# Four-layer transformer decoder with mixed attention and feed-forward steps

A Trainium2 kernel in Tile, and a series of changes to it. Each change is traced through the code, then its result is given.

The kernel keeps 8192 tokens resident as sixteen 512-token tiles `X[c]` and runs twelve steps over them, each a list of Python closures called slots. `staged` and `spread` turn per-chunk generators into slots, `mha` builds its slots from a plan, and the loops at the end play one slot of every active step per pass; a step joins when the step before it has at most `lead` slots left. Matmuls write `psA` (two slots of two banks) and `psB` (four one-bank slots), VectorE and ScalarE evacuate them, GpSimd takes elementwise side work, and DMA moves weights and DRAM buffers. Most scratch tiles share tag `"w"` with 11 slots. Data order follows the order in which the code is traced: each read is tied to the writes traced before it, and a later write waits for earlier reads.

## The inputs

The reference program's inputs, by name, type and shape:

~~~text
x: float32 [128, 64, 128]
ctx_1024: float32 [128, 64, 128]
mask_BxS2_ik0: int32 [128, 64]
mask_Bx1xSxS2_bk0: bool [128, 1, 64, 64]
L0_attn_gate_w: float32 [128, 8]
L0_attn_gate_b: float32 [8]
L0_attn_w1: float32 [8, 128, 512]
L0_attn_b1: float32 [8, 512]
L0_attn_w2: float32 [8, 512, 128]
L0_attn_b2: float32 [8, 128]
L0_xattn_Wq: float32 [128, 128]
L0_xattn_bq: float32 [128]
L0_xattn_Wk: float32 [128, 128]
L0_xattn_bk: float32 [128]
L0_xattn_Wv: float32 [128, 128]
L0_xattn_bv: float32 [128]
L0_ffn_W1: float32 [512, 128]
L0_ffn_b1: float32 [512]
L0_ffn_W2: float32 [128, 512]
L0_ffn_b2: float32 [128]
L1_attn_Wq: float32 [128, 128]
L1_attn_Wk: float32 [128, 128]
L1_attn_Wv: float32 [128, 128]
L1_attn_Wo: float32 [128, 128]
L1_attn_lambda_q1: float32 [8]
L1_attn_lambda_k1: float32 [8]
L1_attn_lambda_q2: float32 [8]
L1_attn_lambda_k2: float32 [8]
L1_xattn_W_q: float32 [128, 128]
L1_xattn_W_k: float32 [128, 128]
L1_xattn_W_v: float32 [128, 128]
L1_xattn_b_v: float32 [128]
L1_xattn_W_o: float32 [128, 128]
L1_xattn_b_o: float32 [128]
L1_ffn_router_w: float32 [32, 128]
L1_ffn_router_b: float32 [32]
L1_ffn_weights1: float32 [32, 128, 32]
L1_ffn_bias1: float32 [32, 32]
L1_ffn_weights2: float32 [32, 32, 128]
L1_ffn_bias2: float32 [32, 128]
L2_attn_Wq: float32 [128, 128]
L2_attn_Wk: float32 [64, 128]
L2_attn_Wv: float32 [64, 128]
L2_attn_Wo: float32 [128, 128]
L2_attn_bo: float32 [128]
L2_xattn_q_w: float32 [128, 128]
L2_xattn_q_b: float32 [128]
L2_xattn_k_w: float32 [128, 128]
L2_xattn_k_b: float32 [128]
L2_xattn_v_w: float32 [128, 128]
L2_xattn_v_b: float32 [128]
L2_ffn_dw_kernel: float32 [128, 1, 3]
L2_ffn_dw_bias: float32 [128]
L2_ffn_pw_w: float32 [128, 128]
L2_ffn_pw_b: float32 [128]
L2_ffn_router_w: float32 [8, 128]
L2_ffn_router_b: float32 [8]
L2_ffn_expert_w: float32 [8, 128, 128]
L2_ffn_expert_b: float32 [8, 128]
L2_ffn_out_w: float32 [128, 128]
L2_ffn_out_b: float32 [128]
L2_ffn_norm_w: float32 [128]
L2_ffn_ff_down_w: float32 [32, 128]
L2_ffn_ff_down_b: float32 [32]
L2_ffn_ff_up_w: float32 [128, 32]
L2_ffn_ff_up_b: float32 [128]
L3_attn_W_qkva: float32 [384, 128]
L3_attn_gamma: float32 [128]
L3_xattn_Wq: float32 [128, 128]
L3_xattn_bq: float32 [128]
L3_xattn_Wk: float32 [128, 128]
L3_xattn_bk: float32 [128]
L3_xattn_Wv: float32 [128, 128]
L3_xattn_bv: float32 [128]
L3_xattn_Wo: float32 [128, 128]
L3_xattn_bo: float32 [128]
L3_ffn_wg: float32 [128, 8]
L3_ffn_W1: float32 [8, 128, 512]
L3_ffn_b1: float32 [8, 512]
L3_ffn_W2: float32 [8, 512, 128]
L3_ffn_b2: float32 [8, 128]
~~~

## The kernel

This version passes the check below. Parts that the changes do not touch are left out, as marked.

~~~python
import math
from contextlib import ExitStack
import numpy as np
import concourse.bass as bass
import concourse.tile as tile
from concourse import mybir
from concourse.masks import make_identity
from concourse._compat import with_exitstack
F32 = mybir.dt.float32
F16 = mybir.dt.float16
BF16 = mybir.dt.bfloat16
I32 = mybir.dt.int32
U8 = mybir.dt.uint8
AF = mybir.ActivationFunctionType
ALU = mybir.AluOpType
AX = mybir.AxisListType
PSUM = bass.MemoryType.PSUM
DRAM = bass.MemoryType.DRAM
P = 128
B, S, D = 128, 64, 128
NTOK = B * S
TPC = 4
CT = TPC * P
BPC = CT // S
NC = NTOK // CT
H, HD = 16, 8
FF, FK = 512, 4
E8, E32 = 8, 32
CAP = int(NTOK / E8 * 1.25) + 1
RT = 11
RP = -(-CAP // RT)
RCAP = RT * RP
GT = 256
NG = 2 * NTOK // GT + E8 - 1
XW = D + 1
NOWHERE = float(2**16)
EW = FF + FK * D + FK + D
LAMBDA_INIT = 0.8 - 0.6 * math.exp(-0.3 * 1)
LN_EPS = 1e-5
NEG = -1e30
SELBIG = float(2.0**100)
RSQRT_SEED = 1597463007.0
SPACES = {
    "big": (8 * 512, 3), "qx": (8 * CT // 2, 3), "vx": (BPC * 8 * 34 + 32, 2), "e": (1024, 2),
    "wts": (11 * P, 2), "tab": (1024, 2), "qk": (2 * CT, 2), "w": (BPC * (S + 2), 11), "t": (256, 4),
}
OWN = {"t1": "t", "t2": "t", "h": "big"}
NBUF = 3
ENDING = 6
LAG = 3
LAYER_WEIGHTS = ["l0x", "l0f", "l1a", "l1x", "l1f", "l2a", "l2x", "l2f", "l3a", "l3x"]
BIAS, PARTS, SHIFT = 0, 64, 112
KEEP_Q, KEEP_K = 128.0, -32768.0
SHIFT_K = 256.0
_PERM = np.array([(2 * n + i) * HD + d for i in range(2) for d in range(HD) for n in range(H // 2)])
def _rope_tables():
# ... lines 57 to 65 left out
    rows = [np.tile(t.T, (H, 1))[_PERM] for t in (c * sc, s * sc, c * (1.0 / sc), s * (1.0 / sc))]
    return np.stack(rows, 1).astype(f32)
def _constants():
# ... lines 69 to 80 left out
    eye = np.tile(np.eye(S, dtype=f32), (1, BPC))
# ... lines 82 to 104 left out
_SMALL = {}
# ... lines 106 to 109 left out
def _square(w):
    return w.reshape(P, -1, P)
def _tall(w):
    return w.reshape(-1, P, P).transpose(1, 0, 2)
def _heads(ws):
    q, k, v, *o = ws
    return [_square(w) for w in (_packed(q), _packed(k), _halves(v), *o)]
def _halves(w):
    return w.reshape(P, 8, 2, HD).transpose(0, 2, 1, 3).reshape(P, P)
def _expert_rows(w1, b1, w2, b2):
    parts = [w1, w2.reshape(E8, FK, P, D).transpose(0, 2, 1, 3).reshape(E8, P, FK * D), b1.reshape(E8, FK, P).transpose(0, 2, 1)]
    return np.concatenate([*parts, np.broadcast_to(b2[:, None], (E8, P, D))], 2).reshape(E8 * P, EW)
def _packed(w):
    return w.reshape(*w.shape[:-1], 8, 2, HD).transpose(*range(w.ndim - 1), w.ndim, w.ndim + 1, w.ndim - 1).reshape(w.shape)
_WEIGHTS = {
# ... lines 125 to 148 left out
_NBLOCKS = {"l0x": 1, "l0f": 8, "l1a": 6, "l1x": 2, "l1f": 8, "l2a": 4, "l2x": 1, "l2f": 11, "l3a": 3, "l3x": 2}
_COLS = [
# ... lines 151 to 171 left out
_ROWS = [
# ... lines 173 to 186 left out
_ROW_WIDTH = {"gateb": 8, "l1frb": 32, "l2frb": 8, "lam": 32}
def _spans(names_widths):
    at, o = {}, 0
    for n, w in names_widths:
        at[n] = (o, o + w)
        o += w
    return at, o
_COL_AT, _NCOL = _spans([(n, w) for n, w, _ in _COLS])
_ROW_AT, _NROW = _spans([(n, _ROW_WIDTH.get(n, P)) for n, _ in _ROWS])
# ... lines 196 to 212 left out
def tile_decoder(ctx: ExitStack, tc: tile.TileContext, a, out):
    nc = tc.nc
    const = ctx.enter_context(tc.tile_pool(name="const", bufs=1))
    space = ctx.enter_context(tc.tile_pool(name="space", bufs=2))
    sm = ctx.enter_context(tc.tile_pool(name="sm", bufs=2))
    psA = ctx.enter_context(tc.tile_pool(name="psA", bufs=2, space=PSUM))
    psB = ctx.enter_context(tc.tile_pool(name="psB", bufs=4, space=PSUM))
    dram = ctx.enter_context(tc.tile_pool(name="dram", bufs=1, space=DRAM))
    mm = nc.tensor.matmul
    V, A, G = nc.vector, nc.scalar, nc.gpsimd
# ... lines 223 to 225 left out
    def resident(name, shape, src, eng=None):
        t = const.tile(shape, F32, tag=name, name=name)
        (eng or nc.sync).dma_start(out=t, in_=src)
        return t
    def work(tag, shape=(P, 512), name=None, dt=F32):
        tag, name = tag if tag in SPACES else OWN.get(tag, "w"), name or tag
        width, bufs = SPACES[tag]
        t = space.tile([P, width], F32, tag=tag, name=name, bufs=bufs)
        n = math.prod(shape[1:])
        t = t if dt == F32 else t.bitcast(dt)
        t = t[: shape[0], :n]
        if len(shape) > 2:
            ax = "abc"[: len(shape) - 1]
            t = t.rearrange(f"p ({' '.join(ax)}) -> p {' '.join(ax)}", **dict(zip(ax[1:], shape[2:])))
        return t
    X = [const.tile([P, TPC, D], F32, tag=f"x{c}", name=f"x{c}") for c in range(NC)]
    for c in range(NC):
        nc.sync.dma_start(out=X[c], in_=x_in[c])
    cols = resident("cols", [P, _NCOL], a["cols"])
# ... lines 245 to 248 left out
    W = {}
    def load_weights(n):
        if 0 < n < 11:
            name = LAYER_WEIGHTS[n - 1]
            W[n] = work("wts", (P, _NBLOCKS[name], P), f"w_{name}")
            nc.sync.dma_start(out=W[n], in_=a["w_" + name])
    def table(name, shape, src):
        t = work("tab", shape, name)
        nc.sync.dma_start(out=t, in_=src)
        return t
    def col(n):
        return cols[:, _COL_AT[n][0] : _COL_AT[n][1]]
    def row(n):
        return rows[:, _ROW_AT[n][0] : _ROW_AT[n][1]]
    def sc(n):
        return small[:, _SMALL[n][0] : _SMALL[n][1]]
    ident = const.tile([P, P], F32, tag="ident", name="ident")
    make_identity(nc, ident)
    ident16 = const.tile([P, P], F16, tag="ident16", name="ident16")
    V.tensor_copy(ident16, ident)
    def bank(name):
        return psB.tile([P, 512], F32, tag="m", name=name)
    def transposed(src, name, bias=None, scale=None, pad=False):
        ps = bank(f"{name}_ps")
        for t in range(TPC):
            nc.tensor.transpose(ps[:, t * P : (t + 1) * P], src[:, t, :], ident)
        dst = work(name)
        if bias is not None:
            A.activation(dst, ps, AF.Identity, bias=bias)
        elif scale is not None:
            A.activation(dst, ps, AF.Identity, scale=scale)
        else:
            A.copy(dst, ps)
        return dst
    def rsqrt(v, n, name, rows_=P):
        y, u, b = (sm.tile([P, n], F32, tag=f"rs{k}{n}", name=f"{name}_{k}")[:rows_] for k in "yub")
# ... lines 285 to 292 left out
    def layernorm(c, r, store=False):
        st = sm.tile([P, TPC, 6], F32, tag="lnst", name="lnst")
        mv = sm.tile([P, TPC, 2], F32, tag="lnmv", name="lnmv")
# ... lines 296 to 299 left out
        v = sm.tile([P, TPC], F32, tag="lnv", name="lnv")
# ... lines 301 to 306 left out
    def with_bias(c, name):
        xb = work("xb", (P, TPC, D))
        G.tensor_tensor(xb, X[c], row(name)[:, None, :].to_broadcast([P, TPC, D]), ALU.add)
        return xb
    def add_norm(c, y, base=None):
        r = work("r", (P, TPC, D))
        V.tensor_tensor(r, y.rearrange("p (t d) -> p t d", t=TPC), X[c] if base is None else base, ALU.add)
        layernorm(c, r)
    def pipelined(items, first, second, before=None):
        st = {}
        last = len(items) - 1
        def slot(n):
            if n == 0 and before:
                before()
            if n <= last:
                st[n] = first(items[n])
            if n:
                second(items[n - 1], st.pop(n - 1))
        return [lambda n=n: slot(n) for n in range(last + 2)]
    def staged(items, *stages):
        def slot(n):
            parts = [stages[k](items[n - k]) for k in range(len(stages)) if 0 <= n - k < len(items)]
            while parts:
                parts = [p for p in parts if next(p, parts) is not parts]
        return [lambda n=n: slot(n) for n in range(len(items) + len(stages) - 1)]
    def spread(items, stage, every):
        active = []
        def slot(n):
            if n % every == 0:
                active.append(stage(items[n // every]))
            step()
            while n == len(items) * every - 1 and active:
                step()
        def step():
            active[:] = [p for p in active if next(p, active) is not active]
        return [lambda n=n: slot(n) for n in range(len(items) * every)]
    def first_of(l, n, revn, shape, name, s=None, oh=None):
        m = sm.tile([*shape, 1], F32, tag=f"fo_m{shape[1]}_{n}", name=f"{name}_m")
        full = [*shape, n]
        V.tensor_reduce(m[:, :, 0], l, AX.X, ALU.max)
        if s is None:
            s = sm.tile(full, F32, tag=f"fo_s{shape[1]}_{n}", name=f"{name}_s")
            oh = sm.tile(full, F32, tag=f"fo_o{shape[1]}_{n}", name=f"{name}_o", bufs=4)
        V.tensor_tensor(s, l, m.to_broadcast(full), ALU.is_equal)
        V.tensor_tensor(s, s, sc(revn)[:, None, :].to_broadcast(full), ALU.mult)
        k = sm.tile([*shape, 1], F32, tag=f"fo_k{shape[1]}_{n}", name=f"{name}_k")
# ... lines 353 to 355 left out
    def logits(srcT, w, n, bias, name):
        ps = bank(f"{name}_ps")
        for t in range(TPC):
            mm(ps[:, t * n : (t + 1) * n], srcT[:, t * P : (t + 1) * P], w, start=True, stop=True)
        l = sm.tile([P, TPC, n], F32, tag=f"lg{n}", name=name)
        v = ps[:, : TPC * n].rearrange("p (t e) -> p t e", t=TPC)
        V.tensor_tensor(l, v, bias[:, None, :].to_broadcast([P, TPC, n]), ALU.add)
        return l
    def top2(l, name):
# ... lines 365 to 368 left out
        d = sm.tile([P, TPC, 1], F32, tag="t2d", name=f"{name}_d")
        V.tensor_tensor(d, m1, m2, ALU.subtract)
        p = sm.tile([P, 2, TPC, 1], F32, tag="t2p", name=f"{name}_p")
# ... lines 372 to 374 left out
        w = sm.tile(full, F32, tag="t2w", name=f"{name}_w")
# ... lines 376 to 379 left out
    def scatter(dst, index, rows_, count, group):
        i = G.indirect_dma_start(
            out=dst[:, :], out_offset=bass.IndirectOffsetOnAxis(ap=index, axis=0),
            in_=rows_, in_offset=None, bounds_check=count - 1, oob_is_err=False,
        ).ins
        if group in scattered:
            tc.declare_no_dep(i, group=group, reason="no two rows have the same place")
        scattered.add(group)
        tc.add_to_no_dep_group(group, i)
    scattered = set()
    k0_dram = dram.tile([NC, P, CT], F32, tag="k0_dram", name="k0_dram")
    k_dram = dram.tile([NC, 3, 2, P, CT], F16, tag="k_dram", name="k_dram")
    v_dram = dram.tile([NTOK, 4, D], F32, tag="v_dram", name="v_dram")
# ... lines 393 to 416 left out
    NT = NTOK // P
    def tmp(name, shape=(P, NT), dt=F32):
        return sm.tile(list(shape), dt, tag=f"nt_{name}", name=f"nt_{name}", bufs=1)
    def moe_top2():
        buf = dram.tile([NG * GT, XW], F32, tag="moe_x", name="moe_x")
        yt = dram.tile([2 * NTOK, D], F32, tag="moe_y", name="moe_y")
# ... lines 423 to 430 left out
        lg = work("o", full, "lg")
        def gate(c, xT):
            ps = bank("lg_ps")
            for t in range(TPC):
                mm(ps[:, t * E8 : (t + 1) * E8], xT[:, t * P : (t + 1) * P], col("gatew"), start=True, stop=True)
            v = ps[:, : TPC * E8].rearrange("p (t e) -> p t e", t=TPC)
            V.tensor_tensor(lg[:, c * TPC : (c + 1) * TPC, :], v, row("gateb")[:, None, :].to_broadcast([P, TPC, E8]), ALU.add)
        for f in pipelined(range(NC), lambda c: transposed(X[c], "xT"), gate):
            f()
        o1, m1 = first_of(lg, E8, "rev8", [P, NT], "moe1", work("s", full), work("o1", full))
# ... lines 441 to 444 left out
        V.tensor_tensor(d, m1[:, :, 0], m2[:, :, 0], ALU.subtract)
        A.activation(wt[:, 0], d, AF.Sigmoid)
        A.activation(wt[:, 1], d, AF.Sigmoid, scale=-1.0)
        oh = work("oh", full)
        V.tensor_tensor(oh, o1, o2, ALU.add)
# ... lines 450 to 482 left out
        def send(c):
            for n in range(2):
                x = work(f"send{n}", (P, TPC, XW))
                V.tensor_copy(x[:, :, :D], X[c])
                V.tensor_copy(x[:, :, D], ids[:, n, c * TPC : (c + 1) * TPC])
                for t in range(TPC):
                    k = c * TPC + t
                    scatter(buf, si[:, n, k : k + 1], x[:, t, :], NG * GT, "moe_x")
        W_, XG, trio = {}, {}, [None]
        def weights(g):
            if g % 3 == 0:
                trio[0] = work("big", (P, 3, EW), "experts")
            W_[g] = trio[0][:, g % 3]
            G.indirect_dma_start(
                out=W_[g], out_offset=None, in_=a["l0e"], in_offset=bass.IndirectOffsetOnAxis(ap=wi[:, g : g + 1], axis=0),
                bounds_check=E8 * P - 1, oob_is_err=False,
            )
        def begin(g):
            XG[g] = work("xg", (P, GT // P, XW))
            nc.sync.dma_start(out=XG[g], in_=buf[g * GT : (g + 1) * GT, :].rearrange("(p j) d -> p j d", p=P))
        def hidden(g):
            x, w = XG.pop(g), W_[g]
            to = sm.tile([P, GT // P], I32, tag="moe_to", name="moe_to", bufs=3)
            V.tensor_copy(to, x[:, :, D])
            ps = bank("xT_ps")
            for j in range(GT // P):
                nc.tensor.transpose(ps[:, j * P : (j + 1) * P], x[:, j, :D], ident)
            xT = work("xT", (P, GT))
            V.tensor_copy(xT, ps[:, :GT])
            hT = work("e", (P, FK, GT), "hT")
            ps = psA.tile([P, FK, GT], F32, tag="s", name="h_ps")
            for k in range(FK):
                mm(ps[:, k, :], w[:, k * P : (k + 1) * P], xT, start=True, stop=True)
            b = FF + FK * D
            for k in range(FK):
# ... lines 518 to 558 left out
        def sending(c):
            context(c)
            send(c)
        return [lambda c=c: sending(c) for c in range(NC)] + pipelined(range(NG), first, output)
    combined = []
    def projected(w, srcT, name, bias=None):
        ps = bank(f"{name}_ps")
        mm(ps, w, srcT, start=True, stop=True)
        t = work(name)
        if bias is None:
            A.copy(t, ps)
        else:
            A.activation(t, ps, AF.Identity, bias=bias)
        return t
    def xattn_single():
        w = W[1]
        scale = 1.0 / math.sqrt(D)
        st = {}
        def project(c):
            kv = work("qx", (P, 4, CT), "l0x")
            nc.sync.dma_start(out=kv[:, 1], in_=k0_dram[c])
            v = kv[:, 2].rearrange("p (f j d) -> p f j d", f=2, j=2)
            for i in range(2):
                src = v_dram[c * CT : (c + 1) * CT, 0, :].rearrange("(f i j k) d -> i f k j d", f=2, i=2, j=2)[i]
                for f in range(2):
                    nc.sync.dma_start(out=v[i * S : (i + 1) * S, f], in_=src[f])
            xT = transposed(X[c], "xT")
            yield
            ps = bank("qT_ps")
            mm(ps, w[:, 0, :], xT, start=True, stop=True)
            A.activation(kv[:, 0], ps, AF.Identity, bias=col("l0xbq"))
            st[c] = kv
            yield
        def scores(c):
            qT, kT, v, e = (st[c][:, k] for k in range(4))
            s = psA.tile([P, TPC, S], F32, tag="s", name="s1_ps")
            for p in range(TPC):
                for j in range(2):
                    b = slice((2 * p + j) * S, (2 * p + j + 1) * S)
                    mm(s[j * S : (j + 1) * S, p, :], qT[:, b], kT[:, b], start=True, stop=True)
            vz = work("vx", (P, 4, 2, D), "vz")
            for i in range(2):
                A.activation(vz[:, :, i, :], v.rearrange("p (n d) -> p n d", n=4), AF.Copy, scale=sc("vm2")[:, i : i + 1])
            yield
            m = sm.tile([P, TPC, 1], F32, tag="m1", name="m1")
# ... lines 604 to 608 left out
            den = sm.tile([P, TPC], F32, tag="den1", name="den1")
# ... lines 610 to 613 left out
        def values(c):
# ... lines 615 to 637 left out
            yield
        return staged(range(NC), combined[0], project, scores, values)
    def ffn_ternary():
        w = W[2]
        wt = work("tab", (P, 2, FK, P), "tern")
        for n in range(2):
            src = w[:, 4 * n : 4 * n + 4, :].rearrange("p k m -> p (k m)")
            t = work("tmp", (P, 512), "absw")
            s = sm.tile([P, 1], F32, tag="terns", name="terns")
# ... lines 647 to 660 left out
        def hidden(c):
            xT = transposed(X[c], "xT")
            yield
            hT = work("h", (P, FK, 512), "hT")
            for k in range(0, FK, 2):
                ps = psA.tile([P, 2, 512], F32, tag="s", name="h_ps")
                for j in range(2):
                    mm(ps[:, j, :], wt[:, 0, k + j, :], xT, start=True, stop=True)
                for j in range(2):
                    A.activation(hT[:, k + j, :], ps[:, j, :], AF.Gelu, bias=col("l0fb1")[:, k + j : k + j + 1])
                yield
            st[c] = hT
        def output(c):
# ... lines 674 to 682 left out
            yield
        return staged(range(NC), hidden, output)
    VW = {False: 2 * HD + 2, True: 4 * HD + 2}
    KX, QX = [], []
    qk_dram = [dram.tile([4, P, CT], F16, tag=f"qk_dram{i}", name=f"qk_dram{i}") for i in range(NBUF)]
    pad_dram = dram.tile([1, NTOK], F16, tag="pad_dram", name="pad_dram")
    def query_tiles():
        for i in range(NBUF):
            q = work("qx", (P, 8, CT), f"QX{i}", F16)
            G.memset(q.bitcast(F32), 0.0)
            QX.append(q)
    def key_tiles():
        KX[:] = [None] * NBUF
    def key_tile(b):
        if KX[b] is None:
            KX[b] = work("big", (P, 16, 2, CT // 2), f"KX{b}", F16)
            V.memset(KX[b].bitcast(F32), 0.0)
            nc.sync.dma_start(out=KX[b][SHIFT:].rearrange("p g i t -> p (g i t)"), in_=a["c_shift"])
    def set_eye(b, which):
        nc.sync.dma_start(out=QX[b][BIAS : BIAS + S], in_=a["c_eye"][which][:, None, :].to_broadcast([S, 8, CT]))
    def set_bias(b, src):
        dst = KX[b][BIAS : BIAS + S].rearrange("p g i t -> p (g i) t")
        if src is None:
            V.memset(KX[b][BIAS : BIAS + S].bitcast(F32), 0.0)
        else:
            nc.sync.dma_start(out=dst, in_=src)
    def value_tiles(diff):
        w = VW[diff]
        tiles = []
        for i in range(2):
            v = work("vx", (P, BPC * 8 * w + 32), f"VX{i}")
            G.memset(v, 0.0)
            vv = v[:, : BPC * 8 * w].rearrange("p (n w) -> p n w", w=w)
            for j in range(2):
                G.memset(vv[j * S : (j + 1) * S, :, w - 2 + j : w - 1 + j], 1.0)
# ... lines 718 to 731 left out
    def mha(source, project, wv, finish, diff=False, table=None, before=None, cross=None):
# ... lines 733 to 736 left out
        base = chunks_done[0]
        chunks_done[0] += NC
        def buf(c):
            return (base + c) % NBUF
        def prepare(c):
            src[c] = source(c)
        def pack(c):
# ... lines 744 to 746 left out
            t = work("qk", (P, parts, CT), "qkhl", F16)
            project(c, src[c], [t[:, n : n + 2] for n in range(0, parts, 2)])
            nc.sync.dma_start(out=qk_dram[b][:parts].rearrange("s p t -> p s t"), in_=t)
            qv = qk_dram[b][0:2].rearrange("s (r n) t -> (s r) n t", n=8)
# ... lines 751 to 763 left out
        def values(c):
            if not VX:
                VX.extend(value_tiles(diff))
            x = src.pop(c)[-1]
            vv = VX[c % 2][:, : BPC * 8 * w].rearrange("p (s n w) -> p s n w", s=BPC, n=8)
            if cross is not None:
                t = work("vt", (P, BPC, S))
                for i in range(2):
                    h = slice(i * S, (i + 1) * S)
                    rows_c = v_dram[c * CT : (c + 1) * CT, cross, :].rearrange("(s k) (i d) -> i k s d", s=BPC, i=2)
                    nc.sync.dma_start(out=t[h], in_=rows_c[i])
                for i in range(2):
# ... lines 776 to 778 left out
            per = 4 if diff else 8
            for f in range(BPC // per):
                ps = bank("v_ps")
                for s in range(per):
# ... lines 783 to 789 left out
        def keys(c, n, s):
            return KX[buf(c)][:, 2 * n + s // 4].rearrange("p i (k s) -> p (i k) s", s=4)[:, :, s % 4]
        def seq(t, j):
            return slice((2 * t + j) * S, (2 * t + j + 1) * S)
        def largest(c, t):
            b = buf(c)
            if t % 2 == 0:
                mx[c] = sm.tile([P, 2, 8, 2], F32, tag="m16", name="m16")
            s = psA.tile([P, 8, 2 * S], F32, tag="s", name="s_ps")
            for n in range(8):
                for j in range(2):
                    mm(s[j * S : (j + 1) * S, n, :], QX[b][:SHIFT, n, seq(t, j)], keys(c, n, 2 * t + j)[:SHIFT], start=True, stop=True)
            V.tensor_reduce(mx[c][:, t % 2].rearrange("p n i -> p (n i)"), s.rearrange("p n (i k) -> p (n i) k", i=2), AX.X, ALU.max)
        def shift(c, u):
            b = buf(c)
            mh = sm.tile([P, 2, 2, 8], F16, tag="mh", name="mh")
            V.tensor_scalar(mh.rearrange("p t i n -> p t n i"), mx.pop(c), -1.0 / SHIFT_K, None, ALU.mult)
            ps = psB.tile([P, 1024], F16, tag="m", name="mT_ps")
            for t in range(2):
                nc.tensor.transpose(ps[:16, t * P : (t + 1) * P], mh[:, t].rearrange("p i n -> p (i n)"), ident16)
            mT = sm.tile([16, 2 * P], F16, tag="mT", name="mT")
            A.copy(mT, ps[:16, : 2 * P])
            nc.scalar.dma_start(out=QX[b][SHIFT:, :, 256 * u : 256 * u + 256], in_=mT[:, None, :].to_broadcast([16, 8, 256]))
        def weights(c, t):
            b = buf(c)
            s = psA.tile([P, 2, 8, S], F32, tag="s", name="sT_ps")
            for j in range(2):
                for n in range(8):
                    mm(s[:, j, n, :], keys(c, n, 2 * t + j), QX[b][:, n, seq(t, j)], start=True, stop=True)
            es[c, t] = work("e", (P, 2, 8, S))
            A.activation(es[c, t], s, AF.Exp, scale=scale)
        def weighted(c, t):
            e, vv = es.pop((c, t)), VX[c % 2]
            if t == 0:
                os[c] = work("o", (P, TPC, D))
                rcs[c] = sm.tile([P, TPC, 8, 2], F32, tag="rc", name="rc")
# ... lines 826 to 865 left out
        def finishing(c, k):
            if k == 0:
                fin[c] = finish(c, os.pop(c))
            done = next(fin[c], fin) is fin
            assert done or k < ENDING - 1
        plan = {}
        def at(g, f, *args):
            plan.setdefault(g, []).append((f, args))
# ... lines 874 to 876 left out
        if before:
            at(-7, before)
        for c in range(NC):
            g = 4 * c
            at(g - 7, prepare, c)
# ... lines 882 to 894 left out
        def slot(g):
            for f, args in sorted(plan.get(g, []), key=lambda x: order.index(x[0]) if x[0] in order else len(order)):
                f(*args)
        return [lambda g=g: slot(g) for g in range(min(plan), max(plan) + 1)]
    chunks_done = [0]
    def out_projected(c, o, wo, bv=None, base=None):
        oT = transposed(o, "oT", bias=bv)
        base = with_bias(c, base) if base else None
        yield
        y = bank("y")
        for t in range(TPC):
            mm(y[:, t * P : (t + 1) * P], oT[:, t * P : (t + 1) * P], wo, start=True, stop=True)
        yield
        add_norm(c, y, base)
    def lam_neg():
        t = sm.tile([P, 2, HD], F32, tag="lamt", name="lamt")
        s = const.tile([P, 2], F32, tag="lams", name="lams")
# ... lines 912 to 915 left out
        n = const.tile([P, 1], F32, tag="nlam", name="nlam")
# ... lines 917 to 919 left out
    def attn_diff():
# ... lines 921 to 925 left out
        V.tensor_copy(rot, ps[:, : 2 * P].rearrange("p (n m) -> p n m", n=2))
        def project(c, src, t):
            full = [P, BPC, S]
            for n in range(2):
                d = []
                for k, wk in enumerate((w[:, n, :], rot[:, n, :])):
                    ps = bank("rope_ps")
                    mm(ps, wk, src[0], start=True, stop=True)
                    d.append(work("rope", full))
                    V.tensor_tensor(d[k], ps.rearrange("p (b s) -> p b s", b=BPC), rope[:, 2 * n + k, None, :].to_broadcast(full), ALU.mult)
                G.tensor_tensor(d[0], d[0], d[1], ALU.add)
                split(t[n], n, d[0].rearrange("p b s -> p (b s)"))
        def finish(c, o):
            s = work("tmp", (P, TPC, D), "sq")
            V.tensor_tensor(s, o, o, ALU.mult)
            ms = sm.tile([P, TPC * 8], F32, tag="ms32", name="ms32")
# ... lines 942 to 949 left out
            yield
            yield from out_projected(c, o, w[:, 3, :])
        query_tiles()
        key_tiles()
        return mha(self_source, project, w[:, 2, :], finish, diff=True)
    def self_source(c):
        return [transposed(X[c], "xT")]
    def projections(w, bq=None, queries=None):
        def project(c, src, t):
            for n, tn in enumerate(t):
                ps = bank("qk"[n] + "_ps")
                mm(ps, w[:, n, :], src[0], start=True, stop=True)
                b = col(bq) if bq else None
                if queries:
                    ps = queries(c, ps)
                split(tn, n, ps, b)
        return project
    def xattn_causal():
        w = W[4]
        def table(c, b):
            if c < NBUF:
                set_eye(b, 0)
                set_bias(b, a["c_causal"][:, None, :].to_broadcast([S, 32, CT // 2]))
# ... lines 973 to 976 left out
        )
    def attn_alibi():
        w = W[6]
        key_tiles()
        def table(c, b):
            if c < NBUF:
                set_eye(b, 1)
                set_bias(b, a["c_alibi"].rearrange("q g (i t) -> q (g i) t", i=2))
# ... lines 985 to 989 left out
    def xattn_padded():
        m = work("t1", (B, S), "mi", I32)
        nc.sync.dma_start(out=m, in_=a["kpad"])
        f = sm.tile([B, S], F16, tag="padf", name="padf")
        V.tensor_scalar(f, m, 0.0, KEEP_K, ALU.is_gt, ALU.mult)
        ps = psB.tile([P, 1024], F16, tag="m", name="padT_ps")
        nc.tensor.transpose(ps[:S, :B], f, ident16[:B, :B])
        fT = sm.tile([S, B], F16, tag="padfT", name="padfT")
# ... lines 998 to 1008 left out
        def finish(c, o):
            r = work("r", (P, TPC, D))
            G.tensor_tensor(r, o, with_bias(c, "l2xbv"), ALU.add)
            yield
            layernorm(c, r)
        return mha(self_source, projections(W[7], "l2xbq"), None, finish, table=table, cross=2)
    def xattn_masked():
# ... lines 1016 to 1019 left out
        def source(c):
            ms[c] = work("t1", (S, BPC, S), "mu", U8)
            nc.sync.dma_start(out=ms[c], in_=mask[:, c * BPC : (c + 1) * BPC, :])
            return self_source(c)
        def queries(c, ps):
            live = sm.tile([S, BPC], F16, tag="live", name="live")
            V.tensor_reduce(live, ms[c], AX.X, ALU.max)
            lp = bank("live_ps")
            for b in range(BPC):
                mm(lp[:, b * S : (b + 1) * S], live[:, b : b + 1].to_broadcast([S, P]), ident16[:S, :S], start=True, stop=True)
            lv = work("lv")
# ... lines 1031 to 1048 left out
    def ffn_routed():
# ... lines 1050 to 1069 left out
        ident_b = const.tile([P, P], BF16, tag="ident_b", name="ident_b")
        V.tensor_copy(ident_b, ident)
        st = {}
        def route(c):
            xT = transposed(X[c], "xT")
            yield
            l = logits(xT, col("l1fr"), E32, row("l1frb"), "lg32")
            yield
            o, _ = first_of(l, E32, "rev32", [P, TPC], "rt")
# ... lines 1079 to 1081 left out
            ps = psB.tile([P, 1024], BF16, tag="m", name="oh_ps")
# ... lines 1083 to 1086 left out
            G.tensor_scalar(o16[:, 1], o16[:, 0], -1.0, None, ALU.add)
            st[c] = [xT, o16]
            yield
        def hidden(c):
            xT, o16 = st[c]
            h = work("h", (P, 2 * FK, CT), "hT8")
            for k in range(0, 8, 2):
                ps = psA.tile([P, 2, 512], F32, tag="s", name="h_ps")
                for j in range(2):
                    mm(ps[:, j, :], sel[:, k + j, :], o16[:, 1], start=True, stop=False)
                    mm(ps[:, j, :], w[:, k + j, :], xT, start=False, stop=True)
                for j in range(2):
                    A.activation(h[:, k + j, :], ps[:, j, :], AF.Relu, bias=col("l1fb1")[:, k + j : k + j + 1])
                yield
            st[c] = [o16, h]
        def output(c):
# ... lines 1103 to 1114 left out
            yield
        return staged(range(NC), route, hidden, output)
    def ffn_conv():
        w = W[8]
# ... lines 1119 to 1130 left out
        def by_tokens(t):
            return t.rearrange("p (t d) -> p t d", t=TPC)
        def convolve(c):
# ... lines 1134 to 1137 left out
            for t in range(TPC):
                nc.tensor.transpose(ps[:, t * P : (t + 1) * P], X[c][:, t, :], ident)
            xp = work("kT", (P, BPC, S + 2), "xp")
            G.memset(xp[:, :, 0:2], 0.0)
            A.copy(xp[:, :, 2:], ps.rearrange("p (b s) -> p b s", b=BPC))
            yield
            xc = work("qT", (P, BPC, S), "xc")
            A.activation(xc, xp[:, :, 0:S], AF.Identity, bias=col("dwb"), scale=col("dw")[:, 0:1])
            for k in (1, 2):
# ... lines 1147 to 1151 left out
            yield
            x1T = own[0].rearrange("p (b s) -> p b s", b=BPC)
            G.tensor_tensor(x1T, xp[:, :, 2:], own[2].rearrange("p (b s) -> p b s", b=BPC), ALU.add)
            G.tensor_tensor(by_tokens(own[1]), X[c], row("outb")[:, None, :].to_broadcast([P, TPC, D]), ALU.add)
            st[c] = own
# ... lines 1157 to 1168 left out
        def experts(c):
            x1T, _, comb, rw = st[c]
            comb = by_tokens(comb)
            for t in (3, 0, 1, 2):
                ps = psA.tile([P, 2, 512], F32, tag="s", name="ye_ps")
# ... lines 1174 to 1188 left out
        def combine(c):
            _, acc, comb, _ = st[c]
            cT = transposed(by_tokens(comb), "combT")
            yield
            z = bank("z")
            for t in range(TPC):
                q = slice(t * P, (t + 1) * P)
                mm(z[:, q], cT[:, q], w[:, 9, :], start=True, stop=True)
            V.tensor_tensor(acc, acc, z, ALU.add)
            s = work("tmp", name="sq")
            A.activation(s, acc, AF.Square)
            yield
            ms = sm.tile([P, TPC], F32, tag="ms4", name="ms4")
            V.tensor_reduce(ms, by_tokens(s), AX.X, ALU.add)
            V.tensor_scalar(ms, ms, 1.0 / D, 1e-6, ALU.mult, ALU.add)
            y = rsqrt(ms, TPC, "rms")
            yield
            for t in range(TPC):
                h = by_tokens(acc)[:, t, :]
                V.scalar_tensor_tensor(h, h, y[:, t : t + 1], row("normw"), ALU.mult, ALU.mult)
            yield
        def end(c):
            h = by_tokens(st.pop(c)[1])
            hT = transposed(h, "oT")
            base = with_bias(c, "upb")
            G.tensor_tensor(base, base, h, ALU.add)
            yield
            ps = bank("dn_ps")
            mm(ps[:32, :], col("downw"), hT, start=True, stop=True)
            g = work("tmp", (32, 512), "g32")
            A.activation(g, ps[:32, :], AF.Gelu, bias=col("downb")[:32])
            yield
            u = bank("u")
            for t in range(TPC):
                q = slice(t * P, (t + 1) * P)
                mm(u[:, q], g[:, q], w[:32, 10, :], start=True, stop=True)
            add_norm(c, u, base)
            yield
        return staged(range(NC), convolve, route, experts, combine, end)
    def attn_scan():
        w = W[9]
        st = {}
        def normed(c):
            s = work("tmp", (P, TPC, D), "sq")
            ss = sm.tile([P, TPC], F32, tag="ms4", name="ms4")
            for t in range(TPC):
                A.activation(s[:, t, :], X[c][:, t, :], AF.Square, accum_out=ss[:, t : t + 1])
            yield
            V.tensor_scalar(ss, ss, 1e-24, None, ALU.max)
            y = rsqrt(ss, TPC, "rms")
            V.tensor_scalar(y, y, math.sqrt(D), None, ALU.mult)
            yield
            st[c] = work("o", (P, TPC, D), "xn")
            G.tensor_tensor(st[c], X[c], y[:, :, None].to_broadcast([P, TPC, D]), ALU.mult)
            yield
        def project(c):
            xT = transposed(st.pop(c), "xT", scale=col("gamma"))
            yield
            q = bank("q_ps")
            mm(q, w[:, 0, :], xT, start=True, stop=True)
            ps = psA.tile([P, 2, 512], F32, tag="s", name="kva_ps")
            for k in range(2):
                mm(ps[:, 1 - k, :], w[:, 2 - k, :], xT, start=True, stop=True)
            yield
            g = work("qT", name="gate")
            A.activation(g, ps[:, 1, :], AF.Sigmoid)
            G.memset(g.rearrange("p (b s) -> p b s", b=BPC)[:, :, 0:1], 0.0)
            h = st[c] = work("kT", name="scan")
            V.tensor_tensor_scan(h, g, ps[:, 0, :], 0.0, ALU.mult, ALU.add)
            V.tensor_tensor(h, h, q, ALU.mult)
            yield
        def end(c):
            h = st.pop(c)
            y = bank("y")
            for t in range(TPC):
                q = slice(t * P, (t + 1) * P)
                nc.tensor.transpose(y[:, q], h[:, q], ident)
            add_norm(c, y)
            yield
        return staged(range(NC), normed, project, end)
    NROWS = E8 * RCAP
    SW = D + 2
    buf = dram.tile([NROWS, SW], F32, tag="buf", name="buf")
    def clear_buffer():
        n = NROWS // RP // 4
        z = work("big", (RP, n, SW), "z")
        V.memset(z, 0.0)
        V.memset(z[:, :, D : D + 1], NOWHERE)
        for k in range(4):
            dst = buf.rearrange("(p r) d -> p (r d)", p=RP)[:, k * n * SW : (k + 1) * n * SW]
            nc.sync.dma_start(out=dst, in_=z.rearrange("p r d -> p (r d)"))
    def ffn_switch():
        taken = {}
        def route(c):
            full = [P, TPC, E8]
            def small_(name, shape=(P, TPC), dt=F32, bufs=2):
                return sm.tile(list(shape), dt, tag=f"sw_{name}", name=f"sw_{name}", bufs=bufs)
            xT = transposed(X[c], "xT")
            ps = bank("lg_ps")
            for t in range(TPC):
                mm(ps[:, t * E8 : (t + 1) * E8], xT[:, t * P : (t + 1) * P], col("wg"), start=True, stop=True)
            l = sm.tile(full, F32, tag=f"lg{E8}", name="lg")
            V.tensor_copy(l, ps[:, : TPC * E8].rearrange("p (t e) -> p t e", t=TPC))
            yield
            oh, m = first_of(l, E8, "rev8", [P, TPC], "sw")
            V.tensor_tensor(l, l, m.to_broadcast(full), ALU.subtract)
            A.activation(l, l, AF.Exp)
            yield
            ps = bank("in_ps")
            ohf = oh.rearrange("p t e -> p (t e)")
            for k in range(2):
                mm(ps[:, k * 32 : (k + 1) * 32], sq[:, 1 + k, :], ohf, start=True, stop=True)
            inn, tot = (ps[:, k * 32 : (k + 1) * 32].rearrange("p (t e) -> p t e", t=TPC) for k in range(2))
            yield
            n = taken[c] = small_("taken", (P, TPC + 1, E8))
            if c:
                V.tensor_copy(n[:, 0], taken.pop(c - 1)[:, TPC])
            else:
                V.memset(n[:, 0], 0.0)
            for t in range(TPC):
                V.tensor_tensor(n[:, t + 1], n[:, t], tot[:, t], ALU.add)
            ahead = small_("ahead", full)
            V.tensor_tensor(ahead, n[:, :TPC], inn, ALU.add)
            V.tensor_tensor(ahead, ahead, oh, ALU.mult)
            rank, slot, ok, si = small_("rank"), small_("slot"), small_("ok"), small_("si", dt=I32)
            V.tensor_reduce(rank, ahead, AX.X, ALU.add)
            V.tensor_tensor(ahead, oh, sc("iota8")[:, None, :].to_broadcast(full), ALU.mult)
            V.tensor_reduce(slot, ahead, AX.X, ALU.add)
            V.scalar_tensor_tensor(slot, slot, float(RCAP), rank, ALU.mult, ALU.add)
            V.tensor_scalar(ok, rank, float(CAP), NOWHERE, ALU.is_ge, ALU.mult)
            V.tensor_tensor(si, slot, ok, ALU.add)
            x = work("send", (P, TPC, SW))
            cw = x[:, :, D + 1]
            V.tensor_reduce(cw, l, AX.X, ALU.add)
            V.reciprocal(cw, cw)
            V.tensor_copy(x[:, :, D], sc("ids")[:, c * TPC : (c + 1) * TPC])
            A.copy(x[:, :, :D], X[c])
            for t in range(TPC):
# ... lines 1327 to 1330 left out
        GROUPS = [(0, 4), (4, 4), (8, 3)]
# ... lines 1332 to 1341 left out
            yield
        def hidden(eg):
            e, g = eg
            x, n = st[eg], GROUPS[g][1]
            ps = bank("ebT_ps")
            for i in range(n):
                nc.tensor.transpose(ps[:, i * RP : (i + 1) * RP], x[:, i, :D], ident[:RP, :RP])
            xT = work("xT")
            V.tensor_copy(xT[:, : n * RP], ps[:, : n * RP])
            yield
            hT = work("vx", (P, FK, 512), "hT")
            for k in range(0, FK, 2):
                ps = psA.tile([P, 2, 512], F32, tag="s", name="h_ps")
                for j in range(2):
                    mm(ps[:, j, : n * RP], w[e][:, (k + j) * P : (k + j + 1) * P], xT[:, : n * RP], start=True, stop=True)
                for j in range(2):
                    b = FF + FK * D + k + j
                    A.activation(hT[:, k + j, : n * RP], ps[:, j, : n * RP], AF.Gelu, bias=w[e][:, b : b + 1])
                yield
            st[eg] = (x, hT)
        def output(eg):
            e, g = eg
            x, hT = st.pop(eg)
            n = GROUPS[g][1]
            y = bank("y")
            for i in range(n):
                for k in range(FK):
                    mm(y[:RP, i * P : (i + 1) * P], hT[:, k, i * RP : (i + 1) * RP], w[e][:, FF + k * D : FF + (k + 1) * D], start=(k == 0), stop=(k == FK - 1))
                if i % 2:
                    yield
            r = work("r", (RP, n, D))
            V.tensor_tensor(r, y[:RP, : n * P].rearrange("p (i d) -> p i d", i=n), w[e][:RP, None, EW - D :].to_broadcast([RP, n, D]), ALU.add)
            for i in range(n):
                V.scalar_tensor_tensor(r[:, i, :], r[:, i, :], x[:, i, D + 1 : D + 2], x[:, i, :D], ALU.mult, ALU.add)
            yield
            s = sm.tile([P, TPC, 6], F32, tag="lnst", name="lnst")[:RP, :n]
            mv = sm.tile([P, TPC, 2], F32, tag="lnmv", name="lnmv")[:RP, :n]
            for i in range(n):
                V.bn_stats(s[:, i, :], r[:, i, :])
            for i in range(n):
                V.bn_aggr(mv[:, i, :], s[:, i, :])
            v = sm.tile([P, TPC], F32, tag="lnv", name="lnv")
            if n < TPC:
                V.memset(v, 1.0)
            V.tensor_scalar(v[:RP, :n], mv[:, :, 1], LN_EPS, None, ALU.add)
            yv = rsqrt(v, TPC, "ln", RP)[:RP, :n]
            nm = sm.tile([P, TPC], F32, tag="sw_nm", name="sw_nm")[:RP, :n]
            V.scalar_tensor_tensor(nm, mv[:, :, 0], -1.0, yv, ALU.mult, ALU.mult)
            to = sm.tile([P, TPC], I32, tag="sw_to", name="sw_to")[:RP, :n]
            V.tensor_copy(to, x[:, :, D])
            yield
            for i in range(n):
                A.activation(r[:, i, :], r[:, i, :], AF.Identity, scale=yv[:, i : i + 1], bias=nm[:, i : i + 1])
                scatter(out, to[:, i : i + 1], r[:, i, :], NTOK, "out")
            yield
        return spread(range(NC), route, 4) + staged(items, load, hidden, output)
    steps = [
        (moe_top2, 0), (xattn_single, 0), (ffn_ternary, 13), (attn_diff, 2), (xattn_causal, 17), (ffn_routed, 10),
        (attn_alibi, 2), (xattn_padded, 18), (ffn_conv, 10), (attn_scan, 1), (xattn_masked, 2), (ffn_switch, 59),
    ]
    playing = []
    for n, (step, lead) in enumerate(steps):
        while playing and len(playing[-1]) > lead:
            playing = [p for p in playing if p]
            for p in playing:
                p.pop(0)()
        load_weights(n + 1)
        if n == 1:
            clear_buffer()
        playing.append(list(step()))
    while any(playing):
        playing = [p for p in playing if p]
        for p in playing:
            p.pop(0)()
def kernel(**inputs):
    import concourse.bacc as bacc
    from concourse.bass_utils import run_bass_kernel_spmd as run
    nc = bacc.Bacc("TRN2", target_bir_lowering=False, num_devices=1)
    arrays = {f"in_{n}_dram": v for n, v in _laid_out(inputs).items()}
    aps = {
        n[3:-5]: nc.dram_tensor(n, v.shape, mybir.dt.from_np(v.dtype), kind="ExternalInput").ap() for n, v in arrays.items()
    }
    out = nc.dram_tensor("out_0_dram", (NTOK, D), F32, kind="ExternalOutput").ap()
    with tile.TileContext(nc, schedule_with_timeline_sim=True) as tc:
        tile_decoder(tc, aps, out)
    r = run(nc, [arrays], core_ids=[0])
    return r.results[0]["out_0_dram"].reshape(B, S, D)
~~~

## The check

Each version is built for the chip and then run in the instruction-level simulator with its race detector on. The run must end, and the outputs must be finite and agree with the reference within bounds. A version can fail by a data race (a PSUM bank conflict among them), a semaphore race, a deadlock, NaN or inf, wrong values, a read of memory that it has not written, or a refusal by the build. The simulator fills memory that was never written with NaN and refuses most reads of bytes that still belong to an earlier tile. Tile gives a tile its slot at its first write; tiles of one tag take their slots in the order in which the code first writes them, while other ready work may be reordered; a deadlock over slots is found when the kernel is built.

## Change 1, to the kernel above

This one passes the check and is taken as given; a later change starts from it.

~~~diff
--- before.py
+++ after.py
@@ -1244,17 +1244,17 @@
         def project(c):
             xT = transposed(st.pop(c), "xT", scale=col("gamma"))
             yield
+            ps = [bank("kva_ps") for _ in range(2)]
+            for k in range(2):
+                mm(ps[k], w[:, 2 - k, :], xT, start=True, stop=True)
+            g = work("qT", name="gate")
+            A.activation(g, ps[0], AF.Sigmoid)
+            G.memset(g.rearrange("p (b s) -> p b s", b=BPC)[:, :, 0:1], 0.0)
+            h = st[c] = work("kT", name="scan")
+            V.tensor_tensor_scan(h, g, ps[1], 0.0, ALU.mult, ALU.add)
+            yield
             q = bank("q_ps")
             mm(q, w[:, 0, :], xT, start=True, stop=True)
-            ps = psA.tile([P, 2, 512], F32, tag="s", name="kva_ps")
-            for k in range(2):
-                mm(ps[:, 1 - k, :], w[:, 2 - k, :], xT, start=True, stop=True)
-            yield
-            g = work("qT", name="gate")
-            A.activation(g, ps[:, 1, :], AF.Sigmoid)
-            G.memset(g.rearrange("p (b s) -> p b s", b=BPC)[:, :, 0:1], 0.0)
-            h = st[c] = work("kT", name="scan")
-            V.tensor_tensor_scan(h, g, ps[:, 0, :], 0.0, ALU.mult, ALU.add)
             V.tensor_tensor(h, h, q, ALU.mult)
             yield
         def end(c):
@@ -1265,7 +1265,10 @@
                 nc.tensor.transpose(y[:, q], h[:, q], ident)
             add_norm(c, y)
             yield
-        return staged(range(NC), normed, project, end)
+        def whole(c):
+            for stage in (normed, project, end):
+                yield from stage(c)
+        return spread(range(NC), whole, 4)
     NROWS = E8 * RCAP
     SW = D + 2
     buf = dram.tile([NROWS, SW], F32, tag="buf", name="buf")
@@ -1397,7 +1400,7 @@
         return spread(range(NC), route, 4) + staged(items, load, hidden, output)
     steps = [
         (moe_top2, 0), (xattn_single, 0), (ffn_ternary, 13), (attn_diff, 2), (xattn_causal, 17), (ffn_routed, 10),
-        (attn_alibi, 2), (xattn_padded, 18), (ffn_conv, 10), (attn_scan, 1), (xattn_masked, 2), (ffn_switch, 59),
+        (attn_alibi, 2), (xattn_padded, 18), (ffn_conv, 10), (attn_scan, 1), (xattn_masked, 55), (ffn_switch, 59),
     ]
     playing = []
     for n, (step, lead) in enumerate(steps):
~~~

## Change 2, on top of change 1

~~~diff
--- before.py
+++ after.py
@@ -1265,10 +1265,7 @@
                 nc.tensor.transpose(y[:, q], h[:, q], ident)
             add_norm(c, y)
             yield
-        def whole(c):
-            for stage in (normed, project, end):
-                yield from stage(c)
-        return spread(range(NC), whole, 4)
+        return staged(range(NC), normed, project, end)
     NROWS = E8 * RCAP
     SW = D + 2
     buf = dram.tile([NROWS, SW], F32, tag="buf", name="buf")
@@ -1400,7 +1397,7 @@
         return spread(range(NC), route, 4) + staged(items, load, hidden, output)
     steps = [
         (moe_top2, 0), (xattn_single, 0), (ffn_ternary, 13), (attn_diff, 2), (xattn_causal, 17), (ffn_routed, 10),
-        (attn_alibi, 2), (xattn_padded, 18), (ffn_conv, 10), (attn_scan, 1), (xattn_masked, 55), (ffn_switch, 59),
+        (attn_alibi, 2), (xattn_padded, 18), (ffn_conv, 10), (attn_scan, 1), (xattn_masked, 2), (ffn_switch, 59),
     ]
     playing = []
     for n, (step, lead) in enumerate(steps):
~~~

The change returns `attn_scan` to `staged` over `normed`, `project` and `end`, and lets `xattn_masked` start with two slots left, keeping the reordered `project`. Two things are to be checked: whether the two `kva_ps` banks, `q_ps` and `y` fit the four `psB` slots in code order, and whether `st[c]` holds the `xn` or `scan` tile that each stage pops.

`staged` runs slot n as `normed(n)`, `project(n-1)` and `end(n-2)`, one segment of each per round, until all are exhausted. Round one writes banks `xT_ps` and `y`, round two the two `kva_ps`, round three `q_ps`. `transposed` reads `xT_ps` and `add_norm` reads `y` before their segments yield. `A.activation(g, ps[0], AF.Sigmoid)` and the scan over `ps[1]` read both `kva_ps` in round two, and `V.tensor_tensor(h, h, q, ALU.mult)` reads `q_ps` in round three. In code order `attn_scan` holds at most two of four slots, and none past a yield. Each `kva_ps` and `q_ps` output is 512 fp32, the one 2 KiB bank that the Trainium skill's PSUM page allows a matmul.

`normed(n)` stores `xn` in `st[n]` in slot n, round three. `project(n)` pops it in slot n+1, round one, and stores `scan` under that key in round two; `end(n)` pops it in slot n+2.

`xattn_masked` joins after 16 of 18 slots. `prepare(0)` follows slot 16 and `X[0]` was written in slot 2; `X[15]` is written in slot 17, and `prepare(15)` comes 60 masked slots after `prepare(0)`.

Verdict: it passes the check.

Result: the version passed the check.

## Change 3, to the kernel above

This one passes the check and is taken as given; a later change starts from it.

~~~diff
--- before.py
+++ after.py
@@ -1265,7 +1265,10 @@
                 nc.tensor.transpose(y[:, q], h[:, q], ident)
             add_norm(c, y)
             yield
-        return staged(range(NC), normed, project, end)
+        def whole(c):
+            for stage in (normed, project, end):
+                yield from stage(c)
+        return spread(range(NC), whole, 4)
     NROWS = E8 * RCAP
     SW = D + 2
     buf = dram.tile([NROWS, SW], F32, tag="buf", name="buf")
@@ -1397,7 +1400,7 @@
         return spread(range(NC), route, 4) + staged(items, load, hidden, output)
     steps = [
         (moe_top2, 0), (xattn_single, 0), (ffn_ternary, 13), (attn_diff, 2), (xattn_causal, 17), (ffn_routed, 10),
-        (attn_alibi, 2), (xattn_padded, 18), (ffn_conv, 10), (attn_scan, 1), (xattn_masked, 2), (ffn_switch, 59),
+        (attn_alibi, 2), (xattn_padded, 18), (ffn_conv, 10), (attn_scan, 1), (xattn_masked, 56), (ffn_switch, 59),
     ]
     playing = []
     for n, (step, lead) in enumerate(steps):
~~~

## Change 4, on top of change 3

~~~diff
--- before.py
+++ after.py
@@ -1400,7 +1400,7 @@
         return spread(range(NC), route, 4) + staged(items, load, hidden, output)
     steps = [
         (moe_top2, 0), (xattn_single, 0), (ffn_ternary, 13), (attn_diff, 2), (xattn_causal, 17), (ffn_routed, 10),
-        (attn_alibi, 2), (xattn_padded, 18), (ffn_conv, 10), (attn_scan, 1), (xattn_masked, 56), (ffn_switch, 59),
+        (attn_alibi, 2), (xattn_padded, 18), (ffn_conv, 10), (attn_scan, 1), (xattn_masked, 2), (ffn_switch, 59),
     ]
     playing = []
     for n, (step, lead) in enumerate(steps):
~~~

The change lowers the lead of `xattn_masked` from 56 to 2, so that it starts when the spread `attn_scan` has two slots left. Two things are to be checked: whether every `kva_ps` tile is read before `largest` or `weights` needs its `psA` slot, and whether the final `slot` of `spread` finishes `X[15]` before `self_source` transposes it.

Each chunk's generator has seven segments: three of `normed`, three of `project`, one of `end`. `spread` appends chunk c in slot 4c and advances it one segment per slot, so `kva_ps` is written in slot 4c+4 and read for `gate` and `scan` in slot 4c+5; the next chunk's comes in 4c+8. `xattn_masked` joins after 62 of 64 slots, and each pass plays `attn_scan` first. Chunk 14 writes and reads its `kva_ps` in slots 60 and 61, before any masked slot. Chunk 15 does both inside slot 63. At most one of two `psA` slots is therefore in use by `attn_scan`, and no `kva_ps` is live while `largest` or `weights` is called.

Chunk 15 is appended in slot 60 and takes segments one to three in slots 60 to 62. Slot 63 runs the fourth, and `while n == len(items) * every - 1 and active:` holds at n = 63, so segments five to seven follow there, `add_norm` last. `prepare(0)` shares the pass of slot 62, while `X[0]` was written in slot 6. `prepare(15)` is planned 60 slots after `prepare(0)`, long after `X[15]` is written.

Verdict: it passes the check.

Result: the version passed the check.

## Change 5, on top of change 2

~~~diff
--- before.py
+++ after.py
@@ -1397,7 +1397,7 @@
         return spread(range(NC), route, 4) + staged(items, load, hidden, output)
     steps = [
         (moe_top2, 0), (xattn_single, 0), (ffn_ternary, 13), (attn_diff, 2), (xattn_causal, 17), (ffn_routed, 10),
-        (attn_alibi, 2), (xattn_padded, 18), (ffn_conv, 10), (attn_scan, 1), (xattn_masked, 2), (ffn_switch, 59),
+        (attn_alibi, 2), (xattn_padded, 18), (ffn_conv, 10), (attn_scan, 1), (xattn_masked, 55), (ffn_switch, 59),
     ]
     playing = []
     for n, (step, lead) in enumerate(steps):
~~~

The change raises the lead of `xattn_masked` from 2 to 55 while `attn_scan` stays under `staged`. Two things are to be checked: whether the `"w"` tiles of `attn_scan` and `xattn_masked` are released in time for later first writes, and whether `end` has written each `X[c]`, from `X[0]` on, before `prepare` transposes it through `self_source`.

`staged` exhausts its three parts inside a slot, so what `attn_scan` carries in tag `"w"` from slot n to the next is `xn` of chunk n and `scan` of chunk n-1, two of 11 slots. The next slot's `project` and `end` read both in their first segments. The fault lies at the second place.

`attn_scan` has 16 + 3 - 1 = 18 slots. `while playing and len(playing[-1]) > lead:` tests 18 > 55, which is false, so `xattn_masked` is appended before one `attn_scan` slot has been played. `end(c)` runs in slot c+2, so `X[0]` is written in pass 2. The masked plan puts `prepare` of chunk 0 at -7 through `at(g - 7, prepare, c)`, in its first slot: pass 0. There `source` returns `self_source(c)`, which transposes `X[0]`.

This read is traced before the write, so the write waits for the read, and the transpose takes what `ffn_conv` left. Chunk 1 is prepared in pass 4 and written in pass 3, so only chunk 0 is stale. Nothing races; `project` receives `xT` from before the scan for 512 tokens, batches 0 to 7, and their outputs are wrong.

Verdict: it gives wrong values.

Result: the version gave wrong values.

~~~text
output 0 (128, 64, 128): relative error 2.794e-02 (under 2e-2 is asked for); farthest at (0, 62, 38): -2.5699613094329834 for 0.8626706600189209
~~~
